# DeepFM scores: embedding gathers, factorization-machine term and a three-layer network

A Trainium2 kernel in raw Bass, and a series of changes to it. Each change is traced through the code, then its result is given.

The kernel scores 512 rows in four tiles of 128, with 26 categorical fields gathered by Pool into 13 chunks of two embeddings each. The Tensor engine transposes each chunk into one of two PSUM banks and multiplies it through three layers, each operand split into a high and a low fp32r part that the Scalar and Vector engines make. Weights stream through the four slots of `raw`; the Scalar engine writes `w_hi`, the Tensor engine's `twin` copies it into PSUM, and the Vector engine subtracts it to get `w_lo`. The Vector and Scalar engines also form the field sums and squares of the factorization-machine term, and a last pair of matmuls turns both scores into a row that the sync engine stores. All order between engines comes from counting semaphores that each engine awaits in its own program order.

## The inputs

The reference program's inputs, by name, type and shape:

~~~text
r_x_num: float32 [512, 13]
r_x_cat: int32 [512, 26]
L0_rec_bias: float32 [1]
L0_rec_w_num: float32 [13, 1]
L0_rec_lin_cat: float32 [26, 12500, 1]
L0_rec_v_num: float32 [13, 64]
L0_rec_v_cat: float32 [26, 12500, 64]
L0_rec_W1: float32 [1677, 1024]
L0_rec_b1: float32 [1024]
L0_rec_W2: float32 [1024, 512]
L0_rec_b2: float32 [512]
L0_rec_W3: float32 [512, 256]
L0_rec_b3: float32 [256]
L0_rec_Wo: float32 [256, 1]
L0_rec_bo: float32 [1]
~~~

## The kernel

This version passes the check below.

~~~python
from contextlib import ExitStack
import concourse.bass as bass
from concourse import mybir
P = 128
F32 = mybir.dt.float32
F32R = mybir.dt.float32r
BF16 = mybir.dt.bfloat16
I32 = mybir.dt.int32
ALU = mybir.AluOpType
ACT = mybir.ActivationFunctionType
AX = mybir.AxisListType
NUM = 13
FIELDS, VOCAB, K = 26, 12500, 64
ROW = K + 1
BATCH = 512
TILES = BATCH // P
LAST = TILES - 1
H1, H2, H3 = 1024, 512, 256
CHUNKS = FIELDS * K // P
GROUPS = (CHUNKS + 1) // 2
HALF = 512
QUARTER = 256
STACK = 32
NV = K + 2
NW0, NV0, NX0 = 0, H1, H1 + NV
NSEL0 = NX0 + BATCH
NCOLS = NSEL0 + P
NROWS = 16
W1_ITEMS, W2_ITEMS, W3_ITEMS = CHUNKS, (H1 // P) * H2 // H1, (H2 // P) * H3 // H1
ITEMS = W1_ITEMS + W2_ITEMS + W3_ITEMS
RING = 4
SLOTS = 4
def chunks_of(j):
    return 2 * j, min(2 * j + 2, CHUNKS)
def deepfm_kernel(nc, x_cat, table, numeric, row_consts, weights, out):
    with ExitStack() as ctx:
        def sb(name, shape, dt=F32):
            return ctx.enter_context(nc.sbuf_tensor(name, shape, dt))
        def ps(name, shape):
            return ctx.enter_context(nc.psum_tensor(name, shape, F32))
        def sem(name):
            return ctx.enter_context(nc.semaphore(name))
        cat = sb("cat", [P, TILES, FIELDS], I32)
        wrap = sb("wrap", [P, TILES * FIELDS])
        field_base = sb("field_base", [P, TILES, FIELDS], I32)
        rows = sb("rows", [P, TILES, FIELDS], I32)
        g = sb("g", [P, CHUNKS, 2 * ROW])
        ident = sb("ident", [P, P])
        ident_r = sb("ident_r", [P, P], F32R)
        raw = sb("raw", [P, RING, H1])
        w_hi = sb("w_hi", [P, ITEMS, H1], F32R)
        w_lo = sb("w_lo", [P, ITEMS, H1], F32R)
        num_r = sb("num_r", [P, NCOLS], F32R)
        consts = sb("consts", [P, H3 + 2])
        v_sq = sb("v_sq", [STACK, 1])
        x_hi = sb("x_hi", [P, SLOTS, P], F32R)
        x_lo = sb("x_lo", [P, SLOTS, P], F32R)
        h1t_hi = sb("h1t_hi", [P, H1 // P, P], F32R)
        h1t_lo = sb("h1t_lo", [P, H1 // P, P], F32R)
        h2t_hi = sb("h2t_hi", [P, H2 // P, P], F32R)
        h2t_lo = sb("h2t_lo", [P, H2 // P, P], F32R)
        junk_sq = sb("junk_sq", [P, 2 * P], BF16)
        junk_h3 = sb("junk_h3", [P, H3], BF16)
        junk_fm = sb("junk_fm", [P, K], BF16)
        field_sum = sb("field_sum", [P, 2, GROUPS, ROW])
        sq_sum = sb("sq_sum", [P, 2, GROUPS])
        num_terms = sb("num_terms", [P, TILES, NV + 2])
        lin_const = sb("lin_const", [P, 1])
        num_sq_half = sb("num_sq_half", [P, TILES])
        s_vec = sb("s_vec", [P, ROW])
        s_all = sb("s_all", [P, ROW])
        fm_a = sb("fm_a", [P, 1])
        fm_b = sb("fm_b", [P, 1])
        fm_c = sb("fm_c", [P, 1])
        fm = sb("fm", [P, TILES])
        deep = sb("deep", [P, TILES])
        hidden = sb("hidden", [P, NCOLS])
        h1 = hidden[:, 0:H1]
        h2 = hidden[:, H1:H1 + H2]
        x_sq = hidden[0:STACK, NX0:NX0 + BATCH]
        out_row = raw[0:1, 0, 0:BATCH]
        acc1 = [ps(f"acc1_{i}", [P, HALF]) for i in range(2)]
        xt_ps = [ps(f"xt_ps{i}", [P, HALF]) for i in range(2)]
        ht_ps = [ps(f"ht_ps{i}", [P, HALF]) for i in range(2)]
        acc2 = ps("acc2", [P, HALF])
        acc3 = ps("acc3", [P, HALF])
        twin_ps = [ht_ps[0], ht_ps[1], acc2]
        cat_in = [sem(f"cat_in{i}") for i in range(2)]
        num_in = sem("num_in")
        consts_in = sem("consts_in")
        raw_in = [sem(f"raw_in{s}") for s in range(RING)]
        rows_in = [sem(f"rows_in{c}") for c in range(CHUNKS)]
        base_made = sem("base_made")
        zeros_made = sem("zeros_made")
        num_zeroed = sem("num_zeroed")
        ident_made = sem("ident_made")
        ident_r_made = sem("ident_r_made")
        index_step = sem("index_step")
        rows_ready = sem("rows_ready")
        hi_made = sem("hi_made")
        twin_made = sem("twin_made")
        lo_made = sem("lo_made")
        num_hi_made = sem("num_hi_made")
        num_lo_made = sem("num_lo_made")
        squares_made = sem("squares_made")
        num_ps = sem("num_ps")
        num_step = sem("num_step")
        xt_done = sem("xt_done")
        xhi_done = sem("xhi_done")
        xlo_done = sem("xlo_done")
        l1_done = sem("l1_done")
        l1_half0 = sem("l1_half0")
        squared = sem("squared")
        summed = sem("summed")
        relu1a = sem("relu1a")
        relu1b = sem("relu1b")
        h1t_done = sem("h1t_done")
        h1hi_done = sem("h1hi_done")
        h1lo_done = sem("h1lo_done")
        l2_done = sem("l2_done")
        relu2 = sem("relu2")
        relu2b = sem("relu2b")
        h2t_done = sem("h2t_done")
        h2hi_done = sem("h2hi_done")
        h2lo_done = sem("h2lo_done")
        l3_done = sem("l3_done")
        fm_step = sem("fm_step")
        fm_done = sem("fm_done")
        acc3_free = sem("acc3_free")
        deep_done = sem("deep_done")
        row_turned = sem("row_turned")
        result_done = sem("result_done")
        stored = sem("stored")
        block = ctx.enter_context(nc.Block())
        def xt(n):
            return xt_ps[n % 2][:, 0:P]
        def xt_rows(n):
            return xt_ps[n % 2][0:1, P:2 * P]
        def embeddings(j):
            c0, c1 = chunks_of(j)
            return g[:, c0:c1, 1:1 + 2 * K]
        def linear(j):
            c0, c1 = chunks_of(j)
            return g[:, c0:c1, 0:2 * ROW:2 * ROW - 1]
        def chunk_landed(eng, t, c):
            eng.wait_ge(rows_in[c], 32 * (t + 1))
        @block.sync
        def _(sp):
            by_tile = x_cat.rearrange("(t p) f -> p t f", p=P)
            def weight(i):
                if i >= RING:
                    sp.wait_ge(lo_made, 2 * (i - RING + 1))
                sp.dma_start(raw[:, i % RING, :], weights[i]).then_inc(raw_in[i % RING], 16)
            sp.dma_start(cat[:, 0, :], x_cat[0:P, :]).then_inc(cat_in[0], 16)
            weight(0)
            weight(1)
            sp.dma_start(cat[:, 1:TILES, :], by_tile[:, 1:TILES, :]).then_inc(cat_in[1], 16)
            weight(2)
            sp.wait_ge(num_zeroed, 1)
            for k in range(P // STACK):
                sp.dma_start(hidden[k * STACK:k * STACK + NROWS, :], numeric).then_inc(num_in, 16)
            weight(3)
            sp.dma_start(consts[:, :], row_consts).then_inc(consts_in, 16)
            for i in range(RING, ITEMS):
                weight(i)
            flat = out.rearrange("b o -> o b")
            sp.wait_ge(result_done, LAST)
            sp.dma_start(flat[:, 0:LAST * P], out_row[:, 0:LAST * P]).then_inc(stored, 16)
            sp.wait_ge(result_done, TILES)
            sp.dma_start(flat[:, LAST * P:BATCH], out_row[:, LAST * P:BATCH]).then_inc(stored, 16)
            sp.wait_ge(stored, 32)
        @block.gpsimd
        def _(pool):
            pool.iota(field_base[:, :, :], [[0, TILES], [VOCAB, FIELDS]], base=0,
                      channel_multiplier=0).then_inc(base_made, 1)
            pool.memset(ident[:, :], 0.0).then_inc(zeros_made, 1)
            pool.wait_ge(zeros_made, 1)
            pool.affine_select(out=ident[:, :], in_=ident[:, :], compare_op=ALU.not_equal, fill=1.0,
                               base=0, pattern=[[-1, P]], channel_multiplier=1).then_inc(ident_made, 1)
            for t in range(TILES):
                if t < 2:
                    pool.wait_ge(rows_ready, t + 1)
                for c in range(CHUNKS):
                    if t > 0:
                        pool.wait_ge(xt_done, (t - 1) * CHUNKS + c + 1)
                        if c % 2 == 0:
                            pool.wait_ge(squared, (t - 1) * GROUPS + c // 2 + 1)
                            pool.wait_ge(summed, 2 * ((t - 1) * GROUPS + c // 2 + 1))
                    for a in range(2):
                        pool.indirect_dma_start(
                            g[:, c, a * ROW:(a + 1) * ROW], None, table,
                            bass.IndirectOffsetOnAxis(rows[:, t, 2 * c + a:2 * c + a + 1], 0))\
                            .then_inc(rows_in[c], 16)
        @block.scalar
        def _(act):
            def high_part(i):
                act.wait_ge(raw_in[i % RING], 16 * (i // RING + 1))
                act.activation(w_hi[:, i, :], raw[:, i % RING, :], ACT.Copy).then_inc(hi_made, 1)
            def x_high(t, c):
                n = t * CHUNKS + c
                if n >= SLOTS:
                    act.wait_ge(l1_done, n - SLOTS + 1)
                act.wait_ge(xt_done, n + 1)
                act.activation(x_hi[:, n % SLOTS, :], xt(n), ACT.Copy).then_inc(xhi_done, 1)
            def squares(t, j):
                c0, c1 = chunks_of(j)
                for c in range(c0, c1):
                    chunk_landed(act, t, c)
                if j == 0 and t >= 2:
                    act.wait_ge(fm_done, t - 1)
                if t * GROUPS + j > 0:
                    act.wait_ge(squared, t * GROUPS + j)
                act.activation(junk_sq[:, 0:(c1 - c0) * P], embeddings(j), ACT.Square,
                               accum_out=sq_sum[:, t % 2, j:j + 1]).then_inc(squared, 1)
            def numeric_high():
                act.wait_ge(num_in, 64)
                act.activation(num_r[:, :], hidden[:, :], ACT.Copy).then_inc(num_hi_made, 1)
                act.activation(junk_h3[0:STACK, 0:K], hidden[0:STACK, NV0:NV0 + K], ACT.Square,
                               accum_out=v_sq[:, :]).then_inc(squares_made, 1)
            def numeric_squares():
                act.wait_ge(num_lo_made, 3)
                act.activation(x_sq, x_sq, ACT.Square).then_inc(squares_made, 1)
            def hidden1_relu(t):
                act.wait_ge(l1_half0, t + 1)
                act.activation(h1[:, 0:HALF], acc1[0][:, :], ACT.Relu).then_inc(relu1a, 1)
            def hidden1_high(t, a):
                act.wait_ge(h1t_done, 2 * t + a + 1)
                act.activation(h1t_hi[:, 4 * a:4 * a + 4, :], ht_ps[a][:, :], ACT.Copy)\
                   .then_inc(h1hi_done, 1)
            def hidden2_relu(t):
                act.wait_ge(l2_done, t + 1)
                act.activation(h2, acc2[:, :], ACT.Relu).then_inc(relu2, 1)
            def hidden2_high(t):
                act.wait_ge(h2t_done, t + 1)
                act.activation(h2t_hi[:, :, :], ht_ps[0][:, :], ACT.Copy).then_inc(h2hi_done, 1)
            act.wait_ge(ident_made, 1)
            act.activation(ident_r[:, :], ident[:, :], ACT.Copy).then_inc(ident_r_made, 1)
            high_part(0)
            high_part(1)
            for c in range(CHUNKS):
                x_high(0, c)
                if c + 2 <= W1_ITEMS + 1:
                    high_part(c + 2)
                if c % 2 or c == CHUNKS - 1:
                    squares(0, c // 2)
                if c == 4:
                    numeric_high()
                if c == 7:
                    numeric_squares()
            hidden1_relu(0)
            x_high(1, 0)
            high_part(15)
            x_high(1, 1)
            squares(1, 0)
            high_part(16)
            x_high(1, 2)
            high_part(17)
            x_high(1, 3)
            squares(1, 1)
            x_high(1, 4)
            hidden1_high(0, 0)
            hidden1_high(0, 1)
            x_high(1, 5)
            squares(1, 2)
            x_high(1, 6)
            hidden2_relu(0)
            x_high(1, 7)
            squares(1, 3)
            hidden2_high(0)
            for c in range(8, CHUNKS):
                x_high(1, c)
                if c % 2 or c == CHUNKS - 1:
                    squares(1, c // 2)
            for t in range(2, TILES):
                hidden1_relu(t - 1)
                x_high(t, 0)
                hidden1_high(t - 1, 0)
                hidden1_high(t - 1, 1)
                x_high(t, 1)
                squares(t, 0)
                x_high(t, 2)
                hidden2_relu(t - 1)
                x_high(t, 3)
                squares(t, 1)
                hidden2_high(t - 1)
                for c in range(4, CHUNKS):
                    x_high(t, c)
                    if c % 2 or c == CHUNKS - 1:
                        squares(t, c // 2)
            hidden1_relu(LAST)
            hidden1_high(LAST, 0)
            hidden1_high(LAST, 1)
            act.wait_ge(l2_done, TILES)
            act.activation(hidden[:, H1:H1 + QUARTER], acc2[:, 0:QUARTER], ACT.Relu).then_inc(relu2, 1)
            for a in range(2):
                act.wait_ge(h2t_done, TILES + a)
                act.activation(h2t_hi[:, 2 * a:2 * a + 2, :], ht_ps[a][:, 0:2 * P], ACT.Copy)\
                   .then_inc(h2hi_done, 1)
        @block.vector
        def _(dve):
            flat = cat[:, :, :].rearrange("p t f -> p (t f)")
            all_rows = rows[:, :, :].rearrange("p t f -> p (t f)")
            base = field_base[:, :, :].rearrange("p t f -> p (t f)")
            def row_numbers(cols, step):
                dve.tensor_scalar(wrap[:, cols], flat[:, cols], 0.0, float(VOCAB), ALU.is_lt, ALU.mult)\
                   .then_inc(index_step, 1)
                dve.wait_ge(index_step, step + 1)
                dve.scalar_tensor_tensor(wrap[:, cols], flat[:, cols], -float(VOCAB), wrap[:, cols],
                                         ALU.max, ALU.add).then_inc(index_step, 1)
                dve.wait_ge(index_step, step + 2)
                dve.wait_ge(base_made, 1)
                dve.scalar_tensor_tensor(all_rows[:, cols], wrap[:, cols], float(VOCAB - 1), base[:, cols],
                                         ALU.min, ALU.add).then_inc(rows_ready, 1)
            def low_part(d):
                i, cols = d // 2, slice(d % 2 * HALF, (d % 2 + 1) * HALF)
                dve.wait_ge(twin_made, d + 1)
                dve.tensor_tensor(w_lo[:, i, cols], raw[:, i % RING, cols], twin_ps[d % 3][:, :],
                                  ALU.subtract).then_inc(lo_made, 1)
            def numeric_low(parts, cols):
                tile = num_r[parts, cols]
                dve.tensor_tensor(tile, hidden[parts, cols], tile.bitcast(F32), ALU.subtract)\
                   .then_inc(num_lo_made, 1)
            def numeric_terms():
                dve.wait_ge(num_ps, 1)
                terms = acc3[:, 0:TILES * (NV + 2)].rearrange("p (t v) -> p t v", t=TILES)
                dve.tensor_copy(num_terms[:, :, 0:NV + 1], terms[:, :, 0:NV + 1])\
                   .then_inc(acc3_free, 1)
                dve.wait_ge(consts_in, 16)
                dve.tensor_tensor(lin_const[:, :], consts[:, H3:H3 + 1], consts[:, H3 + 1:H3 + 2],
                                  ALU.add).then_inc(num_step, 1)
                dve.wait_ge(acc3_free, 1)
                dve.wait_ge(num_step, 1)
                dve.tensor_scalar(num_sq_half[:, :], num_terms[:, :, NV], -0.5, lin_const[:, :],
                                  ALU.mult, ALU.add).then_inc(num_step, 1)
                dve.wait_ge(num_step, 2)
                dve.tensor_tensor(num_terms[:, :, K], num_terms[:, :, K], num_sq_half[:, :],
                                  ALU.add).then_inc(num_step, 1)
            def x_low(t, c):
                n = t * CHUNKS + c
                dve.wait_ge(xhi_done, n + 1)
                dve.tensor_tensor(x_lo[:, n % SLOTS, :], xt(n), x_hi[:, n % SLOTS, :].bitcast(F32),
                                  ALU.subtract).then_inc(xlo_done, 1)
            def sums(t, j):
                for c in range(*chunks_of(j)):
                    chunk_landed(dve, t, c)
                dve.tensor_reduce(field_sum[:, t % 2, j, 0:K],
                                  embeddings(j).rearrange("p c (a k) -> p k c a", a=2),
                                  AX.XY, ALU.add).then_inc(summed, 1)
                dve.tensor_reduce(field_sum[:, t % 2, j, K:ROW], linear(j), AX.XY, ALU.add)\
                   .then_inc(summed, 1)
            def hidden1_relu(t):
                dve.wait_ge(l1_done, (t + 1) * CHUNKS)
                dve.tensor_scalar(h1[:, HALF:H1], acc1[1][:, :], 0.0, None, ALU.max).then_inc(relu1b, 1)
            def hidden1_low(t, a):
                dve.wait_ge(h1hi_done, 2 * t + a + 1)
                dve.tensor_tensor(h1t_lo[:, 4 * a:4 * a + 4, :],
                                  ht_ps[a][:, :].rearrange("p (c b) -> p c b", b=P),
                                  h1t_hi[:, 4 * a:4 * a + 4, :].bitcast(F32), ALU.subtract)\
                   .then_inc(h1lo_done, 1)
            def hidden2_low(t):
                dve.wait_ge(h2hi_done, t + 1)
                dve.tensor_tensor(h2t_lo[:, :, :], ht_ps[0][:, :].rearrange("p (c b) -> p c b", b=P),
                                  h2t_hi[:, :, :].bitcast(F32), ALU.subtract).then_inc(h2lo_done, 1)
            def interactions(t):
                dve.wait_ge(summed, 2 * (t + 1) * GROUPS)
                dve.tensor_reduce(s_vec[:, :], field_sum[:, t % 2, :, :].rearrange("p j k -> p k j"), AX.X,
                                  ALU.add).then_inc(fm_step, 1)
                dve.wait_ge(fm_step, 5 * t + 1)
                dve.tensor_tensor(s_all[:, :], s_vec[:, :], num_terms[:, t, 0:ROW], ALU.add)\
                   .then_inc(fm_step, 1)
                dve.wait_ge(squared, (t + 1) * GROUPS)
                dve.tensor_reduce(fm_b[:, :], sq_sum[:, t % 2, :], AX.X, ALU.add).then_inc(fm_step, 1)
                dve.wait_ge(fm_step, 5 * t + 3)
                dve.tensor_tensor_reduce(junk_fm[:, :], s_all[:, 0:K], s_all[:, 0:K], 0.5, 0.0,
                                         ALU.mult, ALU.add, fm_a[:, :]).then_inc(fm_step, 1)
                dve.scalar_tensor_tensor(fm_c[:, :], fm_b[:, :], -0.5, s_all[:, K:ROW],
                                         ALU.mult, ALU.add).then_inc(fm_step, 1)
                dve.wait_ge(fm_step, 5 * t + 5)
                dve.tensor_tensor(fm[:, t:t + 1], fm_c[:, :], fm_a[:, :], ALU.add).then_inc(fm_done, 1)
            def deep_sum(t):
                dve.wait_ge(l3_done, t + 1)
                dve.scalar_tensor_tensor(junk_h3[:, :], acc3[:, 0:H3], 0.0, consts[:, 0:H3],
                                         ALU.max, ALU.mult, accum_out=deep[:, t:t + 1])\
                   .then_inc(deep_done, 1)
            def result_row(t, n):
                dve.wait_ge(row_turned, t + 1)
                dve.tensor_copy(out_row[:, t * P:(t + 1) * P], xt_rows(n)).then_inc(result_done, 1)
            dve.memset(hidden[:, :], 0.0).then_inc(num_zeroed, 1)
            dve.wait_ge(cat_in[0], 16)
            row_numbers(slice(0, FIELDS), 0)
            dve.wait_ge(cat_in[1], 16)
            row_numbers(slice(FIELDS, TILES * FIELDS), 2)
            low_part(0)
            low_part(1)
            for c in range(CHUNKS):
                x_low(0, c)
                low_part(2 * c + 2)
                low_part(2 * c + 3)
                if c % 2 or c == CHUNKS - 1:
                    sums(0, c // 2)
                if c == 5:
                    dve.wait_ge(num_hi_made, 1)
                    numeric_low(slice(2 * STACK, P), slice(0, NX0))
                if c == 6:
                    numeric_low(slice(STACK, 2 * STACK), slice(NX0, NCOLS))
                    numeric_low(slice(2 * STACK, 3 * STACK), slice(NX0, NCOLS))
                if c == 10:
                    numeric_terms()
            hidden1_relu(0)
            x_low(1, 0)
            low_part(28)
            low_part(29)
            x_low(1, 1)
            low_part(30)
            low_part(31)
            x_low(1, 2)
            low_part(32)
            low_part(33)
            x_low(1, 3)
            low_part(34)
            low_part(35)
            sums(1, 0)
            sums(1, 1)
            x_low(1, 4)
            dve.wait_ge(num_step, 3)
            interactions(0)
            hidden1_low(0, 0)
            hidden1_low(0, 1)
            x_low(1, 5)
            sums(1, 2)
            x_low(1, 6)
            x_low(1, 7)
            sums(1, 3)
            hidden2_low(0)
            x_low(1, 8)
            x_low(1, 9)
            sums(1, 4)
            x_low(1, 10)
            deep_sum(0)
            x_low(1, 11)
            sums(1, 5)
            x_low(1, 12)
            sums(1, 6)
            result_row(0, CHUNKS + 11)
            for t in range(2, TILES):
                hidden1_relu(t - 1)
                x_low(t, 0)
                hidden1_low(t - 1, 0)
                hidden1_low(t - 1, 1)
                x_low(t, 1)
                interactions(t - 1)
                sums(t, 0)
                x_low(t, 2)
                x_low(t, 3)
                sums(t, 1)
                hidden2_low(t - 1)
                x_low(t, 4)
                x_low(t, 5)
                sums(t, 2)
                x_low(t, 6)
                deep_sum(t - 1)
                x_low(t, 7)
                sums(t, 3)
                x_low(t, 8)
                result_row(t - 1, t * CHUNKS + 7)
                for c in range(9, CHUNKS):
                    x_low(t, c)
                    if c % 2 or c == CHUNKS - 1:
                        sums(t, c // 2)
            hidden1_relu(LAST)
            hidden1_low(LAST, 0)
            hidden1_low(LAST, 1)
            interactions(LAST)
            dve.wait_ge(l2_done, TILES + 1)
            dve.tensor_scalar(hidden[:, H1 + QUARTER:H1 + H2], xt_ps[0][:, 0:QUARTER], 0.0, None, ALU.max)\
               .then_inc(relu2b, 1)
            for a in range(2):
                dve.wait_ge(h2hi_done, TILES + a)
                dve.tensor_tensor(h2t_lo[:, 2 * a:2 * a + 2, :],
                                  ht_ps[a][:, 0:2 * P].rearrange("p (c b) -> p c b", b=P),
                                  h2t_hi[:, 2 * a:2 * a + 2, :].bitcast(F32), ALU.subtract)\
                   .then_inc(h2lo_done, 1)
            deep_sum(LAST)
            result_row(LAST, 1)
        @block.tensor
        def _(pe):
            halves = [(acc1[a], slice(a * HALF, (a + 1) * HALF)) for a in range(2)]
            pick = num_r[:, NSEL0:NCOLS]
            def twin(i):
                pe.wait_ge(hi_made, i + 1)
                for a in range(2):
                    d = 2 * i + a
                    if d >= 3:
                        pe.wait_ge(lo_made, d - 2)
                    pe.matmul(twin_ps[d % 3][:, :], ident_r[:, :], w_hi[:, i, a * HALF:(a + 1) * HALF],
                              start=True, stop=True).then_inc(twin_made, 1)
            def turn_rows(t, c):
                n = t * CHUNKS + c
                if n >= 2:
                    pe.wait_ge(xlo_done, n - 1)
                chunk_landed(pe, t, c)
                pe.transpose(xt(n), g[:, c, 1:1 + P], ident[:, :]).then_inc(xt_done, 1)
            def layer1_a(t, c):
                n = t * CHUNKS + c
                if c == 0 and t > 0:
                    pe.wait_ge(relu1a, t)
                    pe.wait_ge(relu1b, t)
                pe.wait_ge(xhi_done, n + 1)
                for acc, w in halves:
                    pe.matmul(acc[:, :], x_hi[:, n % SLOTS, :], w_hi[:, c, w], start=(c == 0), stop=False)
            def layer1_b(t, c):
                n = t * CHUNKS + c
                if t == 0:
                    pe.wait_ge(lo_made, 2 * (c + 1))
                for acc, w in halves:
                    pe.matmul(acc[:, :], x_hi[:, n % SLOTS, :], w_lo[:, c, w], start=False, stop=False)
                pe.wait_ge(xlo_done, n + 1)
                for acc, w in halves:
                    mm = pe.matmul(acc[:, :], x_lo[:, n % SLOTS, :], w_hi[:, c, w], start=False, stop=False)
                mm.then_inc(l1_done, 1)
            def layer1_last(t):
                c = CHUNKS - 1
                n = t * CHUNKS + c
                if t == 0:
                    pe.wait_ge(lo_made, 2 * (c + 1))
                pe.wait_ge(xhi_done, n + 1)
                for a, (acc, w) in enumerate(halves):
                    pe.matmul(acc[:, :], x_hi[:, n % SLOTS, :], w_hi[:, c, w], start=False, stop=False)
                    pe.matmul(acc[:, :], x_hi[:, n % SLOTS, :], w_lo[:, c, w], start=False, stop=False)
                    if a == 0:
                        pe.wait_ge(xlo_done, n + 1)
                    pe.matmul(acc[:, :], x_lo[:, n % SLOTS, :], w_hi[:, c, w], start=False, stop=True)\
                        .then_inc(l1_half0 if a == 0 else l1_done, 1)
            def layer1_numeric(t):
                for acc, w in halves:
                    pe.matmul(acc[:, :], num_r[:, NX0 + t * P:NX0 + (t + 1) * P], num_r[:, w],
                              start=False, stop=False)
            def step(t, c):
                layer1_a(t, c)
                turn_rows(t, c + 1)
                layer1_b(t, c)
            def numeric_terms():
                pe.wait_ge(num_lo_made, 3)
                pe.wait_ge(squares_made, 2)
                for t in range(TILES):
                    at = t * (NV + 2)
                    pe.matmul(acc3[:, at:at + NV], num_r[:, NX0 + t * P:NX0 + (t + 1) * P],
                              num_r[:, NV0:NV0 + NV], start=True, stop=True)
                    mm = pe.matmul(acc3[:, at + NV:at + NV + 1], x_sq[:, t * P:(t + 1) * P], v_sq[:, :],
                                   start=True, stop=True)
                mm.then_inc(num_ps, 1)
            def turn_hidden1(t):
                for a, relu in enumerate((relu1a, relu1b)):
                    pe.wait_ge(relu, t + 1)
                    if t == 0:
                        pe.wait_ge(lo_made, 2 * ITEMS)
                    elif a == 0:
                        pe.wait_ge(h2lo_done, t)
                    else:
                        pe.wait_ge(h1lo_done, 2 * t)
                    for c in range(4):
                        mm = pe.transpose(ht_ps[a][:, c * P:(c + 1) * P],
                                          h1[:, a * HALF + c * P:a * HALF + (c + 1) * P], ident[:, :])
                    mm.then_inc(h1t_done, 1)
            def layer2(t, half):
                if half == 0:
                    if t > 0:
                        pe.wait_ge(relu2, t)
                    pe.matmul(acc2[:, :], pick, num_r[:, 0:H2], start=True, stop=False)
                chunks = [(c, W1_ITEMS + c // 2, slice(c % 2 * H2, (c % 2 + 1) * H2))
                          for c in range(4 * half, 4 * half + 4)]
                pe.wait_ge(h1hi_done, 2 * t + half + 1)
                for c, i, w in chunks:
                    pe.matmul(acc2[:, :], h1t_hi[:, c, :], w_hi[:, i, w], start=False, stop=False)
                    pe.matmul(acc2[:, :], h1t_hi[:, c, :], w_lo[:, i, w], start=False, stop=False)
                pe.wait_ge(h1lo_done, 2 * t + half + 1)
                for c, i, w in chunks:
                    mm = pe.matmul(acc2[:, :], h1t_lo[:, c, :], w_hi[:, i, w], start=False,
                                   stop=(c == H1 // P - 1))
                if half == 1:
                    mm.then_inc(l2_done, 1)
            def turn_hidden2(t):
                pe.wait_ge(relu2, t + 1)
                pe.wait_ge(h1lo_done, 2 * t + 1)
                for c in range(4):
                    mm = pe.transpose(ht_ps[0][:, c * P:(c + 1) * P], h2[:, c * P:(c + 1) * P],
                                      ident[:, :])
                mm.then_inc(h2t_done, 1)
            i3 = W1_ITEMS + W2_ITEMS
            def layer3_high(chunks):
                for c in chunks:
                    w = slice(c * H3, (c + 1) * H3)
                    pe.matmul(acc3[:, 0:H3], h2t_hi[:, c, :], w_hi[:, i3, w], start=False, stop=False)
                    pe.matmul(acc3[:, 0:H3], h2t_hi[:, c, :], w_lo[:, i3, w], start=False, stop=False)
            def layer3_low(chunks, last):
                for c in chunks:
                    mm = pe.matmul(acc3[:, 0:H3], h2t_lo[:, c, :], w_hi[:, i3, c * H3:(c + 1) * H3],
                                   start=False, stop=(last and c == H2 // P - 1))
                return mm
            def layer3_bias(t):
                if t == 0:
                    pe.wait_ge(acc3_free, 1)
                else:
                    pe.wait_ge(deep_done, t)
                pe.matmul(acc3[:, 0:H3], pick, num_r[:, H2:H2 + H3], start=True, stop=False)
            def layer3(t):
                layer3_bias(t)
                pe.wait_ge(h2hi_done, t + 1)
                layer3_high(range(4))
                pe.wait_ge(h2lo_done, t + 1)
                layer3_low(range(4), True).then_inc(l3_done, 1)
            def result_row(t, n):
                pe.wait_ge(fm_done, t + 1)
                pe.matmul(xt_rows(n), fm[:, t:t + 1], ident[:, :], start=True, stop=False)
                pe.wait_ge(deep_done, t + 1)
                pe.matmul(xt_rows(n), deep[:, t:t + 1], ident[:, :], start=False, stop=True)\
                    .then_inc(row_turned, 1)
            pe.wait_ge(ident_r_made, 1)
            twin(0)
            turn_rows(0, 0)
            for c in range(CHUNKS - 1):
                twin(c + 1)
                step(0, c)
                if c == 8:
                    numeric_terms()
                if c == 9:
                    layer1_numeric(0)
            twin(CHUNKS)
            layer1_last(0)
            turn_rows(1, 0)
            twin(14)
            step(1, 0)
            twin(15)
            step(1, 1)
            twin(16)
            step(1, 2)
            twin(17)
            step(1, 3)
            turn_hidden1(0)
            layer2(0, 0)
            step(1, 4)
            layer2(0, 1)
            step(1, 5)
            step(1, 6)
            turn_hidden2(0)
            step(1, 7)
            layer3(0)
            step(1, 8)
            layer1_numeric(1)
            step(1, 9)
            step(1, 10)
            layer1_a(1, 11)
            turn_rows(1, 12)
            pe.wait_ge(xlo_done, CHUNKS + 12)
            result_row(0, CHUNKS + 11)
            layer1_b(1, 11)
            layer1_last(1)
            for t in range(2, TILES):
                if t == 2:
                    pe.wait_ge(result_done, 1)
                turn_rows(t, 0)
                turn_hidden1(t - 1)
                layer2(t - 1, 0)
                step(t, 0)
                layer2(t - 1, 1)
                step(t, 1)
                step(t, 2)
                turn_hidden2(t - 1)
                step(t, 3)
                layer3(t - 1)
                step(t, 4)
                layer1_numeric(t)
                step(t, 5)
                step(t, 6)
                layer1_a(t, 7)
                turn_rows(t, 8)
                pe.wait_ge(xlo_done, t * CHUNKS + 8)
                result_row(t - 1, t * CHUNKS + 7)
                layer1_b(t, 7)
                pe.wait_ge(result_done, t)
                for c in range(8, CHUNKS - 1):
                    step(t, c)
                layer1_last(t)
            turn_hidden1(LAST)
            parts = [(acc2[:, 0:QUARTER], 0), (xt_ps[0][:, 0:QUARTER], QUARTER)]
            def part2(c, at):
                i, w0 = W1_ITEMS + c // 2, c % 2 * H2 + at
                return i, slice(w0, w0 + QUARTER)
            def part2_high(chunks, acc, at):
                for c in chunks:
                    i, w = part2(c, at)
                    pe.matmul(acc, h1t_hi[:, c, :], w_hi[:, i, w], start=False, stop=False)
                    pe.matmul(acc, h1t_hi[:, c, :], w_lo[:, i, w], start=False, stop=False)
            def part2_low(chunks, acc, at):
                for c in chunks:
                    i, w = part2(c, at)
                    mm = pe.matmul(acc, h1t_lo[:, c, :], w_hi[:, i, w], start=False,
                                   stop=(c == H1 // P - 1))
                return mm
            pe.wait_ge(relu2, LAST)
            for acc, at in parts:
                pe.matmul(acc, pick, num_r[:, at:at + QUARTER], start=True, stop=False)
            pe.wait_ge(h1hi_done, 2 * LAST + 1)
            for acc, at in parts:
                part2_high(range(0, 4), acc, at)
            pe.wait_ge(h1lo_done, 2 * LAST + 1)
            for acc, at in parts:
                part2_low(range(0, 4), acc, at)
            pe.wait_ge(h1hi_done, 2 * LAST + 2)
            part2_high(range(4, 8), *parts[0])
            pe.wait_ge(h1lo_done, 2 * LAST + 2)
            part2_low(range(4, 8), *parts[0]).then_inc(l2_done, 1)
            part2_high(range(4, 8), *parts[1])
            pe.wait_ge(relu2, TILES)
            for c in range(2):
                mm = pe.transpose(ht_ps[0][:, c * P:(c + 1) * P], h2[:, c * P:(c + 1) * P], ident[:, :])
            mm.then_inc(h2t_done, 1)
            part2_low(range(4, 8), *parts[1]).then_inc(l2_done, 1)
            layer3_bias(LAST)
            pe.wait_ge(h2hi_done, TILES)
            layer3_high(range(0, 2))
            pe.wait_ge(relu2b, 1)
            for c in range(2):
                mm = pe.transpose(ht_ps[1][:, c * P:(c + 1) * P], h2[:, (2 + c) * P:(3 + c) * P], ident[:, :])
            mm.then_inc(h2t_done, 1)
            pe.wait_ge(h2lo_done, TILES)
            layer3_low(range(0, 2), False)
            pe.wait_ge(h2hi_done, TILES + 1)
            layer3_high(range(2, 4))
            pe.wait_ge(h2lo_done, TILES + 1)
            layer3_low(range(2, 4), True).then_inc(l3_done, 1)
            result_row(LAST, 1)
def kernel(r_x_num, r_x_cat, L0_rec_bias, L0_rec_w_num, L0_rec_lin_cat, L0_rec_v_num, L0_rec_v_cat,
           L0_rec_W1, L0_rec_b1, L0_rec_W2, L0_rec_b2, L0_rec_W3, L0_rec_b3, L0_rec_Wo, L0_rec_bo):
    import numpy as np
    import concourse.bacc as bacc
    from concourse.bass_utils import run_bass_kernel_spmd
    f32 = np.float32
    x_num, x_cat = np.asarray(r_x_num), np.ascontiguousarray(r_x_cat)
    W1, W2, W3 = np.asarray(L0_rec_W1), np.asarray(L0_rec_W2), np.asarray(L0_rec_W3)
    v_cat, lin_cat = np.asarray(L0_rec_v_cat), np.asarray(L0_rec_lin_cat)
    table = np.empty((FIELDS, VOCAB, ROW), f32)
    table[0::2, :, 1:], table[0::2, :, :1] = v_cat[0::2], lin_cat[0::2]
    table[1::2, :, :K], table[1::2, :, K:] = v_cat[1::2], lin_cat[1::2]
    table = table.reshape(FIELDS * VOCAB, ROW)
    numeric = np.zeros((NROWS, NCOLS), f32)
    numeric[:NUM, :H1] = W1[:NUM]
    numeric[NUM, :H1] = np.asarray(L0_rec_b1)
    numeric[NUM + 1, :H2] = np.asarray(L0_rec_b2)
    numeric[NUM + 1, H2:H2 + H3] = np.asarray(L0_rec_b3)
    numeric[:NUM, NV0:NV0 + K] = np.asarray(L0_rec_v_num)
    numeric[:NUM, NV0 + K:NV0 + K + 1] = np.asarray(L0_rec_w_num)
    numeric[:NUM, NX0:NSEL0] = x_num.T
    numeric[NUM, NX0:NSEL0] = 1.0
    numeric[NUM + 1, NSEL0:] = 1.0
    row_consts = np.empty((P, H3 + 2), f32)
    row_consts[:, :H3] = np.asarray(L0_rec_Wo)[:, 0]
    row_consts[:, H3] = np.asarray(L0_rec_bias)
    row_consts[:, H3 + 1] = np.asarray(L0_rec_bo)
    weights = np.concatenate([
        W1[NUM:].reshape(W1_ITEMS, P, H1),
        W2.reshape(W2_ITEMS, 2, P, H2).transpose(0, 2, 1, 3).reshape(W2_ITEMS, P, H1),
        W3.reshape(W3_ITEMS, 4, P, H3).transpose(0, 2, 1, 3).reshape(W3_ITEMS, P, H1)])
    arrays = {"x_cat": x_cat, "table": table, "numeric": numeric, "row_consts": row_consts,
              "weights": weights}
    nc = bacc.Bacc("TRN2", target_bir_lowering=False, num_devices=1)
    args = [nc.dram_tensor(f"in_{name}", a.shape, mybir.dt.from_np(a.dtype), kind="ExternalInput").ap()
            for name, a in arrays.items()]
    out = nc.dram_tensor("out", (BATCH, 1), F32, kind="ExternalOutput").ap()
    deepfm_kernel(nc, *args, out)
    r = run_bass_kernel_spmd(nc, [{f"in_{name}": a for name, a in arrays.items()}], core_ids=[0])
    return r.results[0]["out"]
~~~

## The check

Each version is built for the chip and then run in the instruction-level simulator with its race detector on. The run must end, and the outputs must be finite and agree with the reference within bounds. A version can fail by a data race (a PSUM bank conflict among them), a semaphore race, a deadlock, NaN or inf, wrong values, a read of memory that it has not written, or a refusal by the build. The simulator fills memory that was never written with NaN and refuses most reads of bytes that still belong to an earlier tile.

## Change 1, to the kernel above

~~~diff
--- before.py
+++ after.py
@@ -85,6 +85,7 @@
         acc2 = ps("acc2", [P, HALF])
         acc3 = ps("acc3", [P, HALF])
         twin_ps = [ht_ps[0], ht_ps[1], acc2]
+        quarter_ps = [ht_ps[0], ht_ps[1], xt_ps[1], acc1[0]]
         cat_in = [sem(f"cat_in{i}") for i in range(2)]
         num_in = sem("num_in")
         consts_in = sem("consts_in")
@@ -132,6 +133,8 @@
         result_done = sem("result_done")
         stored = sem("stored")
         block = ctx.enter_context(nc.Block())
+        def quarter(q):
+            return slice(q * QUARTER, (q + 1) * QUARTER)
         def xt(n):
             return xt_ps[n % 2][:, 0:P]
         def xt_rows(n):
@@ -151,17 +154,27 @@
                 if i >= RING:
                     sp.wait_ge(lo_made, 2 * (i - RING + 1))
                 sp.dma_start(raw[:, i % RING, :], weights[i]).then_inc(raw_in[i % RING], 16)
+            def numeric_stacks(k0, k1):
+                for k in range(k0, k1):
+                    sp.dma_start(hidden[k * STACK:k * STACK + NROWS, :], numeric).then_inc(num_in, 16)
             sp.dma_start(cat[:, 0, :], x_cat[0:P, :]).then_inc(cat_in[0], 16)
             weight(0)
             weight(1)
+            chunk_landed(sp, 0, 0)
             sp.dma_start(cat[:, 1:TILES, :], by_tile[:, 1:TILES, :]).then_inc(cat_in[1], 16)
             weight(2)
+            chunk_landed(sp, 0, 1)
+            weight(3)
+            chunk_landed(sp, 0, 2)
+            weight(4)
+            weight(5)
             sp.wait_ge(num_zeroed, 1)
-            for k in range(P // STACK):
-                sp.dma_start(hidden[k * STACK:k * STACK + NROWS, :], numeric).then_inc(num_in, 16)
-            weight(3)
+            numeric_stacks(0, 2)
+            weight(6)
+            numeric_stacks(2, 4)
+            weight(7)
             sp.dma_start(consts[:, :], row_consts).then_inc(consts_in, 16)
-            for i in range(RING, ITEMS):
+            for i in range(8, ITEMS):
                 weight(i)
             flat = out.rearrange("b o -> o b")
             sp.wait_ge(result_done, LAST)
@@ -243,9 +256,9 @@
                     high_part(c + 2)
                 if c % 2 or c == CHUNKS - 1:
                     squares(0, c // 2)
-                if c == 4:
+                if c == 7:
                     numeric_high()
-                if c == 7:
+                if c == 9:
                     numeric_squares()
             hidden1_relu(0)
             x_high(1, 0)
@@ -287,9 +300,13 @@
                     x_high(t, c)
                     if c % 2 or c == CHUNKS - 1:
                         squares(t, c // 2)
-            hidden1_relu(LAST)
-            hidden1_high(LAST, 0)
-            hidden1_high(LAST, 1)
+            act.wait_ge(l1_half0, TILES)
+            for q in range(2):
+                act.activation(h1[:, quarter(q)], acc1[0][:, quarter(q)], ACT.Relu).then_inc(relu1a, 1)
+            for q in range(4):
+                act.wait_ge(h1t_done, 2 * LAST + q + 1)
+                act.activation(h1t_hi[:, 2 * q:2 * q + 2, :], quarter_ps[q][:, 0:QUARTER], ACT.Copy)\
+                   .then_inc(h1hi_done, 1)
             act.wait_ge(l2_done, TILES)
             act.activation(hidden[:, H1:H1 + QUARTER], acc2[:, 0:QUARTER], ACT.Relu).then_inc(relu2, 1)
             for a in range(2):
@@ -394,17 +411,20 @@
             low_part(1)
             for c in range(CHUNKS):
                 x_low(0, c)
+                if c == 2:
+                    dve.wait_ge(cat_in[1], 16)
+                    row_numbers(slice(FIELDS, TILES * FIELDS), 2)
                 low_part(2 * c + 2)
                 low_part(2 * c + 3)
                 if c % 2 or c == CHUNKS - 1:
                     sums(0, c // 2)
-                if c == 5:
+                if c == 7:
                     dve.wait_ge(num_hi_made, 1)
                     numeric_low(slice(2 * STACK, P), slice(0, NX0))
-                if c == 6:
+                if c == 8:
                     numeric_low(slice(STACK, 2 * STACK), slice(NX0, NCOLS))
                     numeric_low(slice(2 * STACK, 3 * STACK), slice(NX0, NCOLS))
-                if c == 10:
+                if c == 11:
                     numeric_terms()
             hidden1_relu(0)
             x_low(1, 0)
~~~

The change reorders the early loads, moves the numeric steps, adds a `row_numbers` call at `c == 2`, and splits the Scalar engine's last hidden-layer work into quarters. Two things are to be checked: whether `h1t_done` reaches every value that the four-quarter loop awaits, and whether the `index_step` waits in each `row_numbers` call order that call's own writes to `wrap` and `rows`.

On the Tensor engine `h1t_done` is raised by `turn_hidden1`, twice per tile, so four tiles bring it to 8. The new Scalar loop awaits `2 * LAST + q + 1`, which is 7, 8, 9 and 10. The last two counts are never reached, so the Scalar engine would block there in the last tile.

Each `row_numbers` call raises `index_step` twice. The calls before the loop, with steps 0 and 2, bring it to 4. The diff keeps both and adds a call with step 2 at `c == 2`. In that third call the `tensor_scalar` writes `wrap[:, cols]`, and `dve.wait_ge(index_step, step + 1)` asks for 3, which old increments already satisfy. The `scalar_tensor_tensor` then reads `wrap` with no wait on the write just before it. The Trainium skill's page "VectorE: DVE Perf Modes" states that the DRAIN between two instructions does not make such a read safe. This is the third chunk of the first tile, ahead of the tail's blocked wait, so the data race is met first.

Verdict: it fails with a data race.

Result: the version failed with a data race.

~~~text
RaceCondition: Single-core race (core 0)
READ(wrap) without proper synchronization with prior op WRITE(wrap) which is DVE instruction #19, but this READ is only synchronized with DVE instructions through #11.
Prior Instruction I-896 : DVE TensorScalarPtr wait:S[cat_in1]>=16 out=[dt.float32@wrap_set+26:[[104, 128], [1, 78]]] in=[dt.int32@cat_set+26:[[104, 128], [1, 78]], 0, 12500] op0=AluOpType.is_lt reverse0=False op1=AluOpType.mult reverse1=False apply_transpose=False is_tensor_scalar_addr=False is_scalar_tensor_tensor=False is_tensor_tensor_scan=False negate_second_output=False  update:S[index_step]++1
[cut]
~~~

## Change 2, to the kernel above

~~~diff
--- before.py
+++ after.py
@@ -239,7 +239,7 @@
             high_part(1)
             for c in range(CHUNKS):
                 x_high(0, c)
-                if c + 2 <= W1_ITEMS + 1:
+                if c + 2 <= W1_ITEMS:
                     high_part(c + 2)
                 if c % 2 or c == CHUNKS - 1:
                     squares(0, c // 2)
~~~

The change tightens the bound in the Scalar engine's first chunk loop, so that `high_part(c + 2)` runs only while `c + 2 <= W1_ITEMS`. Two things are to be checked: whether every item of `w_hi` is written by some `high_part` call before its `twin` reads it, and whether `hi_made` reaches each count that the `twin` calls await.

Before the loop `high_part` runs for items 0 and 1. In the loop, with `W1_ITEMS` at 13, `c + 2 <= W1_ITEMS` admits `c` from 0 to 11, hence items 2 to 13. The later calls are `high_part(15)`, `high_part(16)` and `high_part(17)`. Item 14 of `w_hi` is written by none of them.

`hi_made` stands at 14 after the loop, and `twin(14)` awaits `i + 1`, which is 15. The Tensor engine issues `turn_rows(1, 0)` ahead of it, so the Scalar engine can pass `x_high(1, 0)` and run `high_part(15)`, whose increment makes 15. The count does not tell which item was written: the wait passes, and the first matmul of `twin(14)` reads item 14 of `w_hi`, bytes that hold nothing.

The calls make 17 increments in all, so `twin(17)`, which awaits 18, would block as well. `twin(14)` stands ahead of it on the Tensor queue, so the read of unwritten memory is met first.

Verdict: it reads memory that it has not written, or goes out of bounds.

Result: the version read memory that it had not written, or went out of bounds.

~~~text
RuntimeError: Attempt to read data for sbuf tensor w_hi (id: 14) accessed memory that's uninitialized
~~~

## Change 3, to the kernel above

~~~diff
--- before.py
+++ after.py
@@ -394,17 +394,20 @@
             low_part(1)
             for c in range(CHUNKS):
                 x_low(0, c)
+                if c == 2:
+                    dve.wait_ge(cat_in[1], 16)
+                    row_numbers(slice(FIELDS, TILES * FIELDS), 2)
                 low_part(2 * c + 2)
                 low_part(2 * c + 3)
                 if c % 2 or c == CHUNKS - 1:
                     sums(0, c // 2)
-                if c == 5:
+                if c == 7:
                     dve.wait_ge(num_hi_made, 1)
                     numeric_low(slice(2 * STACK, P), slice(0, NX0))
-                if c == 6:
+                if c == 8:
                     numeric_low(slice(STACK, 2 * STACK), slice(NX0, NCOLS))
                     numeric_low(slice(2 * STACK, 3 * STACK), slice(NX0, NCOLS))
-                if c == 10:
+                if c == 11:
                     numeric_terms()
             hidden1_relu(0)
             x_low(1, 0)
~~~

The change adds a `row_numbers` call at `c == 2` of the Vector engine's first loop and moves the `numeric_low` and `numeric_terms` calls to later chunks. Two things are to be checked: whether the `index_step` and `rows_ready` waits order every write and read of `wrap` and `rows`, and whether `num_lo_made` can reach 3 while `numeric_squares` waits at `c == 7`.

`row_numbers` raises `index_step` twice per call and `rows_ready` once. The calls ahead of the loop, with steps 0 and 2, leave the counts at 4 and 2. The added call at `c == 2` has step 2 again. Its `tensor_scalar` writes `wrap[:, cols]`; `dve.wait_ge(index_step, step + 1)` asks for 3, already passed, so the `scalar_tensor_tensor` reads `wrap` with nothing ordering it after that write. The Trainium skill's page "VectorE: DVE Perf Modes" says that the DRAIN does not make a read after a write on this engine safe. This is a data race.

The second place fails too. `num_lo_made` now gets one increment at `c == 7` and two at `c == 8`. The Scalar engine stops in `numeric_squares` at `c == 7`, awaiting 3, with eight `x_high` calls done. The Vector engine at `c == 8` first meets `x_low(0, c)`, awaiting `xhi_done` at 9, and the ninth `x_high` stands behind `numeric_squares`. That circle closes at the ninth chunk; the Vector queue reaches `c == 2` earlier, so the race is met first.

Verdict: it fails with a data race.

Result: the version failed with a data race.

~~~text
RaceCondition: Single-core race (core 0)
READ(wrap) without proper synchronization with prior op WRITE(wrap) which is DVE instruction #19, but this READ is only synchronized with DVE instructions through #11.
Prior Instruction I-888 : DVE TensorScalarPtr wait:S[cat_in1]>=16 out=[dt.float32@wrap_set+26:[[104, 128], [1, 78]]] in=[dt.int32@cat_set+26:[[104, 128], [1, 78]], 0, 12500] op0=AluOpType.is_lt reverse0=False op1=AluOpType.mult reverse1=False apply_transpose=False is_tensor_scalar_addr=False is_scalar_tensor_tensor=False is_tensor_tensor_scan=False negate_second_output=False  update:S[index_step]++1
[cut]
~~~

## Change 4, to the kernel above

This one passes the check and is taken as given; a later change starts from it.

~~~diff
--- before.py
+++ after.py
@@ -132,6 +132,8 @@
         result_done = sem("result_done")
         stored = sem("stored")
         block = ctx.enter_context(nc.Block())
+        def quarter(q):
+            return slice(q * QUARTER, (q + 1) * QUARTER)
         def xt(n):
             return xt_ps[n % 2][:, 0:P]
         def xt_rows(n):
@@ -151,6 +153,9 @@
                 if i >= RING:
                     sp.wait_ge(lo_made, 2 * (i - RING + 1))
                 sp.dma_start(raw[:, i % RING, :], weights[i]).then_inc(raw_in[i % RING], 16)
+            def numeric_stacks(k0, k1):
+                for k in range(k0, k1):
+                    sp.dma_start(hidden[k * STACK:k * STACK + NROWS, :], numeric).then_inc(num_in, 16)
             sp.dma_start(cat[:, 0, :], x_cat[0:P, :]).then_inc(cat_in[0], 16)
             weight(0)
             weight(1)
~~~

## Change 5, on top of change 4

~~~diff
--- before.py
+++ after.py
@@ -85,6 +85,7 @@
         acc2 = ps("acc2", [P, HALF])
         acc3 = ps("acc3", [P, HALF])
         twin_ps = [ht_ps[0], ht_ps[1], acc2]
+        quarter_ps = [ht_ps[0], ht_ps[1], xt_ps[1], acc1[0]]
         cat_in = [sem(f"cat_in{i}") for i in range(2)]
         num_in = sem("num_in")
         consts_in = sem("consts_in")
@@ -248,9 +249,9 @@
                     high_part(c + 2)
                 if c % 2 or c == CHUNKS - 1:
                     squares(0, c // 2)
-                if c == 4:
+                if c == 7:
                     numeric_high()
-                if c == 7:
+                if c == 9:
                     numeric_squares()
             hidden1_relu(0)
             x_high(1, 0)
@@ -292,9 +293,13 @@
                     x_high(t, c)
                     if c % 2 or c == CHUNKS - 1:
                         squares(t, c // 2)
-            hidden1_relu(LAST)
-            hidden1_high(LAST, 0)
-            hidden1_high(LAST, 1)
+            act.wait_ge(l1_half0, TILES)
+            for q in range(2):
+                act.activation(h1[:, quarter(q)], acc1[0][:, quarter(q)], ACT.Relu).then_inc(relu1a, 1)
+            for q in range(4):
+                act.wait_ge(h1t_done, 2 * LAST + q + 1)
+                act.activation(h1t_hi[:, 2 * q:2 * q + 2, :], quarter_ps[q][:, 0:QUARTER], ACT.Copy)\
+                   .then_inc(h1hi_done, 1)
             act.wait_ge(l2_done, TILES)
             act.activation(hidden[:, H1:H1 + QUARTER], acc2[:, 0:QUARTER], ACT.Relu).then_inc(relu2, 1)
             for a in range(2):
@@ -390,26 +395,27 @@
             def result_row(t, n):
                 dve.wait_ge(row_turned, t + 1)
                 dve.tensor_copy(out_row[:, t * P:(t + 1) * P], xt_rows(n)).then_inc(result_done, 1)
-            dve.memset(hidden[:, :], 0.0).then_inc(num_zeroed, 1)
             dve.wait_ge(cat_in[0], 16)
             row_numbers(slice(0, FIELDS), 0)
-            dve.wait_ge(cat_in[1], 16)
-            row_numbers(slice(FIELDS, TILES * FIELDS), 2)
+            dve.memset(hidden[:, :], 0.0).then_inc(num_zeroed, 1)
             low_part(0)
             low_part(1)
             for c in range(CHUNKS):
                 x_low(0, c)
+                if c == 2:
+                    dve.wait_ge(cat_in[1], 16)
+                    row_numbers(slice(FIELDS, TILES * FIELDS), 2)
                 low_part(2 * c + 2)
                 low_part(2 * c + 3)
                 if c % 2 or c == CHUNKS - 1:
                     sums(0, c // 2)
-                if c == 5:
+                if c == 7:
                     dve.wait_ge(num_hi_made, 1)
                     numeric_low(slice(2 * STACK, P), slice(0, NX0))
-                if c == 6:
+                if c == 8:
                     numeric_low(slice(STACK, 2 * STACK), slice(NX0, NCOLS))
                     numeric_low(slice(2 * STACK, 3 * STACK), slice(NX0, NCOLS))
-                if c == 10:
+                if c == 11:
                     numeric_terms()
             hidden1_relu(0)
             x_low(1, 0)
@@ -472,9 +478,16 @@
                     x_low(t, c)
                     if c % 2 or c == CHUNKS - 1:
                         sums(t, c // 2)
-            hidden1_relu(LAST)
-            hidden1_low(LAST, 0)
-            hidden1_low(LAST, 1)
+            dve.wait_ge(l1_done, TILES * CHUNKS)
+            for q in range(2, 4):
+                dve.tensor_scalar(h1[:, quarter(q)], acc1[1][:, quarter(q - 2)], 0.0, None, ALU.max)\
+                   .then_inc(relu1b, 1)
+            for q in range(4):
+                dve.wait_ge(h1hi_done, 2 * LAST + q + 1)
+                dve.tensor_tensor(h1t_lo[:, 2 * q:2 * q + 2, :],
+                                  quarter_ps[q][:, 0:QUARTER].rearrange("p (c b) -> p c b", b=P),
+                                  h1t_hi[:, 2 * q:2 * q + 2, :].bitcast(F32), ALU.subtract)\
+                   .then_inc(h1lo_done, 1)
             interactions(LAST)
             dve.wait_ge(l2_done, TILES + 1)
             dve.tensor_scalar(hidden[:, H1 + QUARTER:H1 + H2], xt_ps[0][:, 0:QUARTER], 0.0, None, ALU.max)\
@@ -626,9 +639,8 @@
             for c in range(CHUNKS - 1):
                 twin(c + 1)
                 step(0, c)
-                if c == 8:
+                if c == 10:
                     numeric_terms()
-                if c == 9:
                     layer1_numeric(0)
             twin(CHUNKS)
             layer1_last(0)
@@ -686,7 +698,6 @@
                 for c in range(8, CHUNKS - 1):
                     step(t, c)
                 layer1_last(t)
-            turn_hidden1(LAST)
             parts = [(acc2[:, 0:QUARTER], 0), (xt_ps[0][:, 0:QUARTER], QUARTER)]
             def part2(c, at):
                 i, w0 = W1_ITEMS + c // 2, c % 2 * H2 + at
@@ -702,18 +713,35 @@
                     mm = pe.matmul(acc, h1t_lo[:, c, :], w_hi[:, i, w], start=False,
                                    stop=(c == H1 // P - 1))
                 return mm
+            def turn_quarter(q):
+                for c in range(2):
+                    mm = pe.transpose(quarter_ps[q][:, c * P:(c + 1) * P],
+                                      h1[:, (2 * q + c) * P:(2 * q + c + 1) * P], ident[:, :])
+                mm.then_inc(h1t_done, 1)
             pe.wait_ge(relu2, LAST)
             for acc, at in parts:
                 pe.matmul(acc, pick, num_r[:, at:at + QUARTER], start=True, stop=False)
+            pe.wait_ge(h2lo_done, LAST)
+            pe.wait_ge(relu1a, TILES)
+            turn_quarter(0)
+            pe.wait_ge(relu1a, TILES + 1)
+            turn_quarter(1)
+            pe.wait_ge(relu1b, TILES)
+            turn_quarter(2)
             pe.wait_ge(h1hi_done, 2 * LAST + 1)
             for acc, at in parts:
-                part2_high(range(0, 4), acc, at)
-            pe.wait_ge(h1lo_done, 2 * LAST + 1)
+                part2_high(range(0, 2), acc, at)
+            pe.wait_ge(relu1b, TILES + 1)
+            turn_quarter(3)
+            pe.wait_ge(h1hi_done, 2 * LAST + 2)
+            for acc, at in parts:
+                part2_high(range(2, 4), acc, at)
+            pe.wait_ge(h1lo_done, 2 * LAST + 2)
             for acc, at in parts:
                 part2_low(range(0, 4), acc, at)
-            pe.wait_ge(h1hi_done, 2 * LAST + 2)
+            pe.wait_ge(h1hi_done, 2 * LAST + 4)
             part2_high(range(4, 8), *parts[0])
-            pe.wait_ge(h1lo_done, 2 * LAST + 2)
+            pe.wait_ge(h1lo_done, 2 * LAST + 4)
             part2_low(range(4, 8), *parts[0]).then_inc(l2_done, 1)
             part2_high(range(4, 8), *parts[1])
             pe.wait_ge(relu2, TILES)
~~~

The change processes the last tile's first hidden layer in quarters through `quarter_ps` and moves the `hidden` memset, the second `row_numbers` call and the numeric steps later. Two things are to be checked: whether `xt_ps[1]` and `acc1[0]` have no outstanding reader when `turn_quarter` writes them, and whether `numeric_low`, `numeric_squares` and `numeric_terms` can all proceed without a circular wait across engines.

`turn_quarter(2)` writes `xt_ps[1]`. Its earlier readers are `x_high` and `x_low` for odd `n`, the last 51, and the Vector engine's `result_row(t - 1, t * CHUNKS + 7)` at `t` 2. `layer1_last` of the last tile awaits 52 on `xhi_done` and `xlo_done`, every increment there is, and `pe.wait_ge(result_done, t)` covers the row. `turn_quarter(3)` writes `acc1[0]`, last read by the two Scalar relu quarters, which bring `relu1a` from 3 to 5; `pe.wait_ge(relu1a, TILES + 1)` stands ahead of it. Neither bank has a reader left.

`num_in` reaches 64 from copies that need only `num_zeroed`, raised before the Vector loop. Scalar `numeric_high` at `c == 7` frees Vector `numeric_low` at `c == 7` and `c == 8`; the latter needs the Scalar work of chunk 8, ahead of `numeric_squares` at `c == 9`. The Tensor engine's `numeric_terms` follows the step of chunk 10, whose `x_low` precedes the Vector wait at `c == 11`. No circle closes. The moved `row_numbers` finds `index_step` at 2, so its waits for 3 and 4 bind.

Verdict: it passes the check.

Result: the version passed the check.

## Change 6, on top of change 5

~~~diff
--- before.py
+++ after.py
@@ -160,14 +160,21 @@
             sp.dma_start(cat[:, 0, :], x_cat[0:P, :]).then_inc(cat_in[0], 16)
             weight(0)
             weight(1)
+            chunk_landed(sp, 0, 0)
             sp.dma_start(cat[:, 1:TILES, :], by_tile[:, 1:TILES, :]).then_inc(cat_in[1], 16)
             weight(2)
+            chunk_landed(sp, 0, 1)
+            weight(3)
+            chunk_landed(sp, 0, 2)
+            weight(4)
+            weight(5)
             sp.wait_ge(num_zeroed, 1)
-            for k in range(P // STACK):
-                sp.dma_start(hidden[k * STACK:k * STACK + NROWS, :], numeric).then_inc(num_in, 16)
-            weight(3)
+            numeric_stacks(0, 2)
+            weight(6)
+            numeric_stacks(2, 4)
+            weight(7)
             sp.dma_start(consts[:, :], row_consts).then_inc(consts_in, 16)
-            for i in range(RING, ITEMS):
+            for i in range(8, ITEMS):
                 weight(i)
             flat = out.rearrange("b o -> o b")
             sp.wait_ge(result_done, LAST)
~~~

The change reorders the sync engine's loads, placing `chunk_landed` waits between early transfers and issuing the `numeric` copies in two pairs among weights 5 to 7. Two things are to be checked: whether each `rows_in` wait can be met by gathers that need no transfer queued behind it, and whether the `lo_made` waits of weights 4 to 7 can be met before the remaining `numeric` copies are issued.

The sync engine awaits `rows_in` of chunks 0, 1 and 2 at 32, two gathers of 16 each. Pool's gathers for tile 0 await only `rows_ready` at 1, which `row_numbers(slice(0, FIELDS), 0)` raises from `cat_in[0]` and `base_made`. That first `cat` load is queued ahead of all three waits. The second `cat` load is awaited only at Vector `c == 2`, so the gathers do not need it, and the waits are met.

Weights 4 to 7 await `lo_made` at 2, 4, 6 and 8. `low_part(0)` and `low_part(1)` stand before the Vector loop and need item 0. Parts 2 and 3 come at `c` 0, parts 4 and 5 at `c` 1; they need items 1 and 2, already issued. `num_zeroed` is raised ahead of `low_part(0)`. The second numeric pair stands behind `weight(6)`, so a count of 6 releases it, while `num_in` is first awaited in `numeric_high` at `c == 7`. `weight(7)` needs parts 6 and 7 at `c == 2`, hence item 3 and the second `cat` load, both queued earlier. Every wait is met.

Verdict: it passes the check.

Result: the version passed the check.

## Change 7, on top of change 5

~~~diff
--- before.py
+++ after.py
@@ -160,14 +160,21 @@
             sp.dma_start(cat[:, 0, :], x_cat[0:P, :]).then_inc(cat_in[0], 16)
             weight(0)
             weight(1)
+            chunk_landed(sp, 0, 0)
             sp.dma_start(cat[:, 1:TILES, :], by_tile[:, 1:TILES, :]).then_inc(cat_in[1], 16)
             weight(2)
+            chunk_landed(sp, 0, 1)
+            weight(3)
+            chunk_landed(sp, 0, 2)
+            weight(4)
+            weight(5)
             sp.wait_ge(num_zeroed, 1)
-            for k in range(P // STACK):
-                sp.dma_start(hidden[k * STACK:k * STACK + NROWS, :], numeric).then_inc(num_in, 16)
-            weight(3)
+            numeric_stacks(0, 2)
+            weight(6)
+            numeric_stacks(2, 4)
+            weight(7)
             sp.dma_start(consts[:, :], row_consts).then_inc(consts_in, 16)
-            for i in range(RING, ITEMS):
+            for i in range(8, ITEMS):
                 weight(i)
             flat = out.rearrange("b o -> o b")
             sp.wait_ge(result_done, LAST)
@@ -639,8 +646,9 @@
             for c in range(CHUNKS - 1):
                 twin(c + 1)
                 step(0, c)
-                if c == 10:
+                if c == 8:
                     numeric_terms()
+                if c == 9:
                     layer1_numeric(0)
             twin(CHUNKS)
             layer1_last(0)
@@ -698,6 +706,7 @@
                 for c in range(8, CHUNKS - 1):
                     step(t, c)
                 layer1_last(t)
+            turn_hidden1(LAST)
             parts = [(acc2[:, 0:QUARTER], 0), (xt_ps[0][:, 0:QUARTER], QUARTER)]
             def part2(c, at):
                 i, w0 = W1_ITEMS + c // 2, c % 2 * H2 + at
~~~

The change reorders the sync engine's loads around `chunk_landed` waits, moves the Tensor engine's `numeric_terms` to `c == 8`, and calls `turn_hidden1(LAST)` ahead of the `turn_quarter` calls. Two things are to be checked: whether each `h1t_done` count awaited in the tail marks the `quarter_ps` contents its reader expects, and whether `squares_made` can reach 2 while `numeric_terms` waits at `c == 8`.

`turn_hidden1` in the first three tiles brings `h1t_done` to 6. `turn_hidden1(LAST)` now adds counts 7 and 8, and the `turn_quarter` calls add 9 to 12. The Scalar loop awaits 7 to 10, so at 8 it would copy `ht_ps[1]` while that bank holds the turned columns of `h1` from 512 on, not 256 to 511. The counts no longer mark what their readers expect.

`squares_made` reaches 2 in `numeric_squares` at Scalar `c == 9`. That needs the transpose of chunk 9, issued in the step of chunk 8 ahead of the waiting `numeric_terms`, and `num_lo_made` at 3 from Vector `c == 8`, whose `twin(c + 1)` is also ahead. This place holds.

In `turn_hidden1(LAST)`, `pe.wait_ge(relu, t + 1)` asks `relu1a` for 4. Three tiles give 3, the first Scalar quarter 4, the second 5. So the third transpose reads columns 256 to 383 of `hidden` with nothing ordering it after the second quarter's write. It precedes the increment to 7, so this data race comes before the miscounted copies.

Verdict: it fails with a data race.

Result: the version failed with a data race.

~~~text
RaceCondition: Single-core race (core 0)
READ(hidden) without proper synchronization with prior op WRITE(hidden) which is Activation instruction #119, but this READ is only synchronized with Activation instructions through #118.
Prior Instruction I-841 : ACT Activation out=[dt.float32@hidden_set+256:[[1730, 128], [1, 256]]] in=[dt.float32@acc1_0_set+256:[[512, 128], [1, 256]], 0, 1, 0] func=ActivationFunctionType.Relu  update:S[relu1a]++1
Current Instruction I-2182 :  PE Matmult out=[dt.float32@ht_ps0_set+256:[[512, 128], [1, 128]]] in=[dt.float32@ident_set:[[128, 128], [1, 128]], dt.float32@hidden_set+256:[[1730, 128], [1, 128]]] start_tensor_calc=True stop_tensor_calc=True is_transpose=True tile_size=(128, 128) tile_position=(0, 0) 
~~~
